# A change to a kernel

A Trainium2 kernel in raw Bass. Each change is traced through the code before it is run; then its result is given, and at the end why.

## The inputs

From the reference program:

~~~python
kernel_name = 'mk_seq_postln_d1_jaxref_r4_426656'
_drawn_inputs = setup_inputs
def setup_inputs(seed: int=0):
    np.random.seed(seed)
    _w = jnp.asarray
    def _L0_attn_setup():
        import jax, jax.numpy as jnp
        import numpy as np
        from jax import lax
        H = 16
        MB = 16
        LR = 1.0
        ROPE_BASE = 10000.0
        LN_EPS = 1e-05
        def _rotate_half(u):
            u1, u2 = jnp.split(u, 2, axis=-1)
            return jnp.concatenate([-u2, u1], axis=-1)
        key = jax.random.key(seed)
        ks = jax.random.split(key, 4)
        B, S, D = (4, 1024, 512)
        x = jax.random.normal(ks[0], (B, S, D), dtype=jnp.float32)
        scale = 1.0 / np.sqrt(D)
        Wk = jax.random.normal(ks[1], (D, D), dtype=jnp.float32) * scale
        Wv = jax.random.normal(ks[2], (D, D), dtype=jnp.float32) * scale
        Wo = jax.random.normal(ks[3], (D, D), dtype=jnp.float32) * scale
        ln_gamma = jnp.ones((D,), dtype=jnp.float32)
        ln_beta = jnp.zeros((D,), dtype=jnp.float32)
        return {'x': x, 'Wk': Wk, 'Wv': Wv, 'Wo': Wo, 'ln_gamma': ln_gamma, 'ln_beta': ln_beta}
    _L0_attn_in = _L0_attn_setup()
    def _L0_ffn_setup():
        import jax, jax.numpy as jnp
        import numpy as np
        H = 512
        E = 8
        TOPK = 2
        I_MOE = 256
        I_SH = 1024
        def _silu_and_mul(gu):
            g, u = jnp.split(gu, 2, axis=-1)
            return jax.nn.silu(g) * u
        key = jax.random.key(seed)
        ks = jax.random.split(key, 6)
        s = lambda *sh: 1.0 / np.sqrt(sh[-2])
        hidden_states = jax.random.normal(ks[0], (2, 256, H), dtype=jnp.float32)
        w_gate = jax.random.normal(ks[1], (H, E), dtype=jnp.float32) * (1.0 / np.sqrt(H))
        w_gate_up = jax.random.normal(ks[2], (E, H, 2 * I_MOE), dtype=jnp.float32) * (1.0 / np.sqrt(H))
        w_down = jax.random.normal(ks[3], (E, I_MOE, H), dtype=jnp.float32) * (1.0 / np.sqrt(I_MOE))
        w_sh_gate_up = jax.random.normal(ks[4], (H, 2 * I_SH), dtype=jnp.float32) * (1.0 / np.sqrt(H))
        w_sh_down = jax.random.normal(ks[5], (I_SH, H), dtype=jnp.float32) * (1.0 / np.sqrt(I_SH))
        return {'hidden_states': hidden_states, 'w_gate': w_gate, 'w_gate_up': w_gate_up, 'w_down': w_down, 'w_sh_gate_up': w_sh_gate_up, 'w_sh_down': w_sh_down}
    _L0_ffn_in = _L0_ffn_setup()
    _d = {'L0_attn_x': _L0_attn_in['x'], 'L0_attn_Wk': _L0_attn_in['Wk'], 'L0_attn_Wv': _L0_attn_in['Wv'], 'L0_attn_Wo': _L0_attn_in['Wo'], 'L0_attn_ln_gamma': _L0_attn_in['ln_gamma'], 'L0_attn_ln_beta': _L0_attn_in['ln_beta'], 'L0_ffn_w_gate': _L0_ffn_in['w_gate'], 'L0_ffn_w_gate_up': _L0_ffn_in['w_gate_up'], 'L0_ffn_w_down': _L0_ffn_in['w_down'], 'L0_ffn_w_sh_gate_up': _L0_ffn_in['w_sh_gate_up'], 'L0_ffn_w_sh_down': _L0_ffn_in['w_sh_down']}
    _x0 = _d['L0_attn_x']
    _d['L0_attn_x'] = jax.random.normal(jax.random.fold_in(jax.random.key(seed), 1), (4, 512, 512), dtype=_x0.dtype)
    del _x0
    return _d
def setup_inputs(seed=0):
    import zlib
    import numpy as np
    out = dict(_drawn_inputs(seed))
    spreads = {'L0_attn_ln_gamma': (1.0, 0.2), 'L0_attn_ln_beta': (0.0, 0.1)}
    factors = {}
    for name, (base, spread) in spreads.items():
        noise = np.random.default_rng([zlib.crc32(name.encode()), seed]).standard_normal(out[name].shape)
        drawn = base * np.exp(spread * noise) if base else spread * noise
        out[name] = jnp.asarray(drawn.astype(out[name].dtype))
    for name, factor in factors.items():
        out[name] = (out[name] * factor).astype(out[name].dtype)
    return out
~~~

## The kernel

This version passes the check below. Parts that the changes do not touch are left out, as marked.

~~~python
from contextlib import ExitStack
import numpy as np
import concourse.bass as bass
from concourse import mybir
F32 = mybir.dt.float32
F32R = mybir.dt.float32r
ALU = mybir.AluOpType
ACT = mybir.ActivationFunctionType
AX = mybir.AxisListType.X
NT = 16
NB = 4
EPS = 1e-5
RT = 23
SLOTS = RT * 256
class Queue:
    def __init__(self, sem):
        self.sem, self.count, self.items, self.seen = sem, 0, [], {}
    def wait(self, *tokens):
        for t in tokens:
            if t is None:
                continue
            sem, value = t
            if self.seen.get(id(sem), 0) < value:
                self.seen[id(sem)] = value
                self.items.append(("w", sem, value))
    def op(self, fn, *tokens, inc=True):
        self.wait(*tokens)
        self.items.append(("i", fn, self.sem if inc else None, 1))
        if inc:
            self.count += 1
            return (self.sem, self.count)
        return None
    def dma(self, out, in_, stream, *tokens):
        self.wait(*tokens)
        stream.count += 16
        self.items.append(("i", lambda e: e.dma_start(out, in_), stream.sem, 16))
        return (stream.sem, stream.count)
# ... lines 38 to 45 left out
class Stream:
    def __init__(self, sem):
        self.sem, self.count = sem, 0
def program(nc, xT, xtok, wkT, wvT, woT, gam, bet, wg, wgu, wd, wsgu, wsd, cosd, sind, maskd, negid, identd, lowd, constd, upd, out):
    ctx = ExitStack()
    with ctx:
        def sem(name):
            return ctx.enter_context(nc.semaphore(name))
        def sb(stack, name, shape, dt=F32):
            return stack.enter_context(nc.sbuf_tensor(name, [128] + shape, dt))
        PE, DV, AC, PO, SP = (Queue(sem(n)) for n in ("s_pe", "s_dve", "s_act", "s_pool", "s_sp"))
# ... lines 57 to 62 stand in the diff
        low = sb(ctx, "low", [8, 8])
        mhalf = sb(ctx, "mhalf", [1])
        st = sb(ctx, "st", [4, 6])
        mv = sb(ctx, "mv", [4, 2])
        rstd = sb(ctx, "rstd", [4, 2])
        d_const = Stream(sem("d_const"))
        t_ident = SP.dma(ident[:], identd, d_const)
        x1d = nc.dram_tensor("x1d", (2048, 512), F32, kind="Internal").ap()
# ... lines 71 to 85 stand in the diff
        t1 = sb(pa, "t1", [512])
        cosT = sb(pa, "cosT", [512])
        sinT = sb(pa, "sinT", [512])
        mask = sb(pa, "mask", [64])
        negi = sb(pa, "negi", [256])
        r = sb(pa, "r", [2, 2, 512])
        za = sb(pa, "za", [2, 256])
        zst = sb(pa, "zst", [4, 2, 2, 32])
        zT = sb(pa, "zT", [512])
        W = [sb(pa, "WA", [256]), sb(pa, "WB", [256])]
        xn = sb(pa, "xn", [512])
        oh = sb(pa, "oh", [4, 128], F32R)
        ol = sb(pa, "ol", [4, 128], F32R)
        xt = sb(pa, "xt", [2, 512])
        xb = sb(pa, "xb", [512])
        bias = sb(pa, "bias", [512])
        betr = sb(pa, "betr", [4, 128])
        x1p = sb(pa, "x1p", [512])
        x1f = sb(pa, "x1f", [4, 128])
# ... lines 105 to 118 stand in the diff
        t_wo = SP.dma(r[:].rearrange("p a b n -> p (a b) n"), chunked(woT), d_wo)
# ... lines 120 to 136 stand in the diff
        tb = (DV.sem, DV.count)
        for k in range(4):
            tbk = DV.op(lambda e, k=k: e.tensor_scalar(betr[:, k, :], betr[:, k, :], bets[:, k:k + 1], None, ALU.mult), tb, t_c2)
        def prepare_wo():
            for k in range(4):
                t = PE.op(lambda e, k=k: e.matmul(bank[6][:], betr[:, k, :], wor[:, k, :], start=(k == 0), stop=(k == 3)),
                          tbk, t_wo, inc=(k == 3))
# ... lines 144 to 148 left out
        free = {i: () for i in range(8)}
        scan_done = {}
        def project(q, u):
            j, hg, par = u % 2, u // 2, q % 2
            b = 4 + u % 2
            n = 0
            for k in range(4):
                for wt, xx, i in ((WH, xh, 0), (WH, xl, 1), (WL, xh, 2)):
                    n += 1
# ... lines 158 to 190 stand in the diff
        rtok = [None, None]
        ztok = [None, None]
        for h in (0, 1):
            t = PE.op(lambda e, h=h: e.matmul(bank[2 + h][:, 0:256], ident[:], negi[:], start=True, stop=False, skip_group_check=True),
                      t_ident, t_c2)
            wtok[h] = AC.op(lambda e, h=h: e.activation(W[h][:], bank[2 + h][:, 0:256], ACT.Copy, scale=-1.0 / 256), t)
        zst_done = {}
        def scan_z(n, h):
            q, par = n // 8, (n // 8) % 2
            last = None
            for pp in range(4):
                hg, bp = 2 * h + pp // 2, pp % 2
                for g in range(4):
                    c0 = hg * 512 + (n % 8) * 64 + bp * 32
                    last = PE.op(lambda e, g=g, c0=c0, pp=pp: e.matmul(
                        bank[h][32 * g:32 * g + 32, pp * 64:pp * 64 + 64], KK[32 * g:32 * g + 32, par, 0, c0:c0 + 32],
                        W[h][32 * g:32 * g + 32, pp * 64:pp * 64 + 64], start=True, stop=True),
                        wtok[h], rtok[h], *(ready[q] if n % 8 == 0 else ()), inc=(pp == 3 and g == 3))
            ztok[h] = last
        def scan_r(n, h):
            par, i = (n // 8) % 2, n // 2
            rr = r[:, i % 2, n % 2, 256 * h:256 * h + 256]
            r4 = rr.rearrange("p (a b e) -> p a b e", a=4, b=2)
            vb = vst[:, par, n % 8, 128 * h:128 * h + 128].rearrange("p (a e) -> p a e", a=4).unsqueeze(2).to_broadcast([128, 4, 2, 32])
            s = DV.op(lambda e: e.tensor_tensor(r4, bank[h][:, 0:256].rearrange("p (a b e) -> p a b e", a=4, b=2), vb, ALU.subtract),
                      ztok[h], zst_done.get(i - 2), *t_wos)
            mb = mask[:].unsqueeze(1).to_broadcast([128, 4, 64])
            r3 = rr.rearrange("p (a c) -> p a c", a=4)
            rtok[h] = DV.op(lambda e: e.tensor_tensor(r3, r3, mb, ALU.mult), s, t_c2)
            rdone[n, h] = rtok[h]
        rdone = {}
        def scan_g(n, h):
            par, i = (n // 8) % 2, n // 2
            for pp in range(4):
                hg, bp = 2 * h + pp // 2, pp % 2
                for g in range(4):
                    c0 = hg * 512 + (n % 8) * 64 + bp * 32
                    last = PE.op(lambda e, g=g, c0=c0, pp=pp: e.matmul(
                        bank[2 + h][32 * g:32 * g + 32, pp * 64:pp * 64 + 64], KK[32 * g:32 * g + 32, par, 1, c0:c0 + 32],
                        r[32 * g:32 * g + 32, i % 2, n % 2, 256 * h + pp * 64:256 * h + pp * 64 + 64],
                        start=False, stop=(n == 31), skip_group_check=True),
                        rtok[h], wtok[h], inc=(pp == 3 and g == 3))
            gdone[n, h] = last
            if n < 31:
                wtok[h] = AC.op(lambda e: e.activation(W[h][:], bank[2 + h][:, 0:256], ACT.Copy, scale=-1.0 / 256), last)
        gdone = {}
        turn = [6]
        def pick():
# ... lines 239 to 246 stand in the diff
        def out_rows(i):
            par = (i // 4) % 2
            rd = (rdone[2 * i, 0], rdone[2 * i, 1], rdone[2 * i + 1, 0], rdone[2 * i + 1, 1])
            for m in range(2):
                rr = r[:, i % 2, m, :].rearrange("p (a b e) -> p a b e", a=8, b=2)
                zz = za[:, m, :].rearrange("p (a e) -> p a e", a=8)
                vv = vst[:, par, (2 * i + m) % 8, :].rearrange("p (a e) -> p a e", a=8)
                a = PO.op(lambda e, rr=rr, zz=zz: e.tensor_tensor(zz, rr[:, :, 0, :], rr[:, :, 1, :], ALU.add), *rd)
                zo = zst[:, :, m, :, :]
                b = PO.op(lambda e, zz=zz, vv=vv, zo=zo: e.tensor_tensor(
                    zo, zz.rearrange("p (g b) e -> p g b e", g=4), vv.rearrange("p (g b) e -> p g b e", g=4), ALU.add),
                    a, state.get("zT"))
# ... lines 259 to 305 stand in the diff
            a = AC.op(lambda e: e.activation(x1f[:].rearrange("p a b -> p (a b)"), bank[b][:], ACT.Copy), t, state.get("R"))
# ... lines 307 to 386 stand in the diff
        ex = sb(ctx, "ex", [NT, 8])
        sel = sb(ctx, "sel", [NT, 8])
        c0 = sb(ctx, "c0", [NT, 8])
        c1 = sb(ctx, "c1", [NT, 8])
        tot = sb(ctx, "tot", [NT, 8])
        pre = sb(ctx, "pre", [NT, 8])
        cmp_ = sb(ctx, "cmp", [NT, 64])
        ce = sb(ctx, "ce", [3, 8])
# ... lines 395 to 404 stand in the diff
        for Q in (PE, DV, AC, PO, SP):
            Q.wait(*ends)
# ... lines 407 to 442 stand in the diff
            for g in range(4):
                t = PE.op(lambda e, g=g: e.transpose(bank[b][:, g * 128:g * 128 + 128], x1[:, i, g * 128:g * 128 + 128], ident[:]),
                          *free[b], inc=(g == 3))
            c = (i % 8) * 128
            free[b] = split(XH[:, :, c:c + 128], XL[:, :, c:c + 128], bank[b][:].rearrange("p (a b) -> p a b", a=4), t, free=(xfree[0],))
            xtok_[i] = free[b]
        xtok_ = {}
        wtoks = {}
        def bc(ap):
            return ap.unsqueeze(2).to_broadcast([128, NT, 8])
        def routing():
# ... lines 454 to 526 left out
            PO.wait(a, t_idx0, t_c3)
            for i in range(NT):
                for j in range(2):
                    d_scat.count += 16
                    PO.items.append(("i", lambda e, i=i, j=j: e.indirect_dma_start(
                        idxd, bass.IndirectOffsetOnAxis(ap=SI[:, j, i:i + 1], axis=0), cst[:, 8 + RT + i:9 + RT + i], None), d_scat.sem, 16))
                if i % 4 == 3:
                    yield
            ti = SP.dma(idxs[0:2 * RT, :], idxd.rearrange("(c p) a -> c (p a)", p=128), d_idx, (d_scat.sem, d_scat.count), eid_tok[0])
# ... lines 536 to 545 left out
        def gather(j):
            PO.wait(wtoks["idx"], state_x1d, xgfree[j % 2])
            s = d_xg[j % 2]
            for h in range(2):
                s.count += 16
                PO.items.append(("i", lambda e, h=h: e.indirect_dma_start(
                    xg[:, j % 2, h, :], None, x1d, bass.IndirectOffsetOnAxis(ap=idxu[:, 2 * j + h:2 * j + h + 1], axis=0)), s.sem, 16))
            gtok[j] = (s.sem, s.count)
        state_x1d = state["x1d"]
        adone, downs = {}, {}
        acc_tok = {}
        sgfree = [None, None]
        lastdown = [None, None]
        state = {"g": 0}
# ... lines 560 to 567 left out
        def gate_up(w, q):
# ... lines 569 to 571 left out
            for fc in range(2):
# ... lines 573 to 575 left out
                for half in range(2):
                    b = 2 * g2 + half
                    n = 0
                    for k in range(4):
                        c = half * 256 + fc * 128
                        for wt, xx in ((GH, XH), (GH, XL), (GL, XH)):
# ... lines 582 to 592 stand in the diff
            p, ap = w % 2, q % 2
            for j in range(4):
                i = 4 * q + j
                b = 4 + j
                n = 0
                for k in range(2):
                    for aa, ww in ((ah, DH), (ah, DL), (al, DH)):
# ... lines 600 to 641 stand in the diff
            toks = []
            for h in range(2):
                b = 4 + h
                for g in range(4):
                    t = PE.op(lambda e, g=g, h=h, b=b: e.transpose(bank[b][:, g * 128:g * 128 + 128], xg[:, p, h, g * 128:g * 128 + 128], ident[:]),
# ... lines 647 to 655 left out
        def gate_up_r(j):
# ... lines 657 to 659 left out
            for fc in range(2):
                toks = []
                for half in range(2):
                    b = 2 * fc + half
                    n = 0
                    for k in range(4):
                        c = half * 256 + fc * 128
                        for wt, xx in ((GH, RH), (GH, RL), (GL, RH)):
# ... lines 668 to 677 stand in the diff
            pw = w % 2
            ys = []
            for h in range(2):
                b = 6 + h
                n = 0
                for k in range(2):
                    for aa, ww in ((ah, DH), (ah, DL), (al, DH)):
# ... lines 685 to 757 stand in the diff
        def _(eng):
            SP.play(eng)
        @block.tensor
        def _(eng):
            PE.play(eng)
        @block.vector
        def _(eng):
            DV.play(eng)
        @block.scalar
        def _(eng):
            AC.play(eng)
        @block.gpsimd
        def _(eng):
# ... lines 771 to 787 left out
def kernel(**inputs):
# ... lines 789 to 806 left out
    for name, a in arrays:
        a = np.ascontiguousarray(a)
        given[f"in_{name}"] = a
        args.append(nc.dram_tensor(f"in_{name}", a.shape, mybir.dt.from_np(a.dtype), kind="ExternalInput").ap())
    args.append(nc.dram_tensor("out_x", (2048, 512), F32, kind="ExternalOutput").ap())
# ... lines 812 to 814 left out
~~~

## The check

Each version is built for the chip and then run in the instruction-level simulator with its race detector on. The run must end, and the outputs must be finite and agree with the reference within bounds. A version can fail by a data race, a semaphore race, a deadlock, NaN or inf, wrong values, a read of memory that it has not written, or a refusal by the build. The simulator fills memory that was never written with NaN and refuses most reads of bytes that still belong to an earlier tile. The race detector takes semaphore waits and drains, with what follows from them, as order. Queue order serves between TensorE's matmuls and transposes, except in the row-tile case below; on another engine it does not order a compute instruction's write after an earlier compute instruction's read, whatever the distance. It also counts as data races, when nothing orders them, two engines on one PSUM bank and 32-partition quadrant, reads included; two matmuls from different row tiles of one tiling mode into one bank and quadrant; and two Pool instructions in which different Q7 cores both read or both write the same 16 partitions, the cores being counted from each operand's start partition. A wait on an engine's compute instruction covers its earlier compute instructions. Most reads of SBUF or PSUM bytes last written under another tensor's name are refused, padding included.

## Change 1, to the kernel above

~~~diff
--- before.py
+++ after.py
@@ -57,6 +57,11 @@
         bank = [ctx.enter_context(nc.psum_tensor(f"bank{i}", [128, 512], F32)) for i in range(8)]
         x1 = sb(ctx, "x1", [NT, 512])
         ident = sb(ctx, "ident", [128])
+        RAW = sb(ctx, "RAW", [2, 4096])
+        GH = sb(ctx, "GH", [2, 4, 512], F32R)
+        GL = sb(ctx, "GL", [2, 4, 512], F32R)
+        xh = sb(ctx, "xh", [4, 512], F32R)
+        xl = sb(ctx, "xl", [4, 512], F32R)
         logits = sb(ctx, "logits", [NT, 8])
         comb = sb(ctx, "comb", [NT, 8])
         zero = sb(ctx, "zero", [SLOTS // 128])
@@ -71,15 +76,62 @@
         idxd = nc.dram_tensor("idxd", (SLOTS, 1), F32, kind="Internal").ap()
         yd = nc.dram_tensor("yd", (SLOTS, 512), F32, kind="Internal").ap()
         d_x1d, d_zero = Stream(sem("d_x1d")), Stream(sem("d_zero"))
+        items = [("sh", n) for n in range(4)] + [("ex", j) for j in range(RT)] + [("sh", n) for n in range(4)]
+        eid = ctx.enter_context(nc.sbuf_tensor("eid", [128, RT], mybir.dt.int32))
+        d_raw = [Stream(sem("d_raw0")), Stream(sem("d_raw1"))]
+        loaded, gdone_, ddone_, gused, dused = {}, {}, {}, {}, {}
+        eid_tok = [None]
+        graw = RAW[:, :, 0:2048].rearrange("p a (k n) -> p a k n", k=4)
+        draw = RAW[:, :, 2048:3072].rearrange("p a (k n) -> p a k n", k=2)
+        DH = xh[:].rearrange("p (a k) n -> p a k n", a=2)
+        DL = xl[:].rearrange("p (a k) n -> p a k n", a=2)
+        def chunked(ap):
+            return ap.rearrange("(k p) n -> p k n", p=128)
+        def load(w):
+            kind, n = items[w]
+            p = w % 2
+            if w < 2:
+                SP.wait(*scan_done[2 + w])
+            else:
+                SP.wait(*gdone_[w - 2], *ddone_[w - 2])
+            if kind == "sh":
+                SP.dma(graw[:, p, :, 0:256], chunked(wsgu[:, n * 256:n * 256 + 256]), d_raw[p])
+                SP.dma(graw[:, p, :, 256:512], chunked(wsgu[:, 1024 + n * 256:1280 + n * 256]), d_raw[p])
+                loaded[w] = SP.dma(draw[:, p, :, :], chunked(wsd[n * 256:n * 256 + 256, :]), d_raw[p])
+            else:
+                SP.wait(eid_tok[0])
+                s = d_raw[p]
+                s.count += 32
+                def both(e):
+                    v = e.value_load(eid[0:1, n:n + 1], min_val=0, max_val=7)
+                    e.dma_start(graw[:, p, :, :], wgu[bass.ds(v, 1), :, :].rearrange("a (k p) n -> p (a k) n", p=128)).then_inc(s.sem, 16)
+                    return e.dma_start(draw[:, p, :, :], wd[bass.ds(v, 1), :, :].rearrange("a (k p) n -> p (a k) n", p=128))
+                SP.items.append(("i", both, s.sem, 16))
+                loaded[w] = (s.sem, s.count)
+        def split_g(w):
+            p = w % 2
+            f = (gused[w - 2],) if w >= 2 else (a_last[0],)
+            out = ()
+            for k in range(0, 4, 2):
+                out += split(GH[:, p, k:k + 2, :], GL[:, p, k:k + 2, :], graw[:, p, k:k + 2, :], loaded[w], free=f)
+            gdone_[w] = out
+        def split_d(w):
+            p = w % 2
+            f = (dused[w - 2],) if w >= 2 else (a_last[0],)
+            a = AC.op(lambda e: e.activation(DH[:, p, :, :], draw[:, p, :, :], ACT.Copy), loaded[w], *f)
+            b = PO.op(lambda e: e.tensor_tensor(DL[:, p, :, :], draw[:, p, :, :], DH[:, p, :, :].bitcast(F32), ALU.subtract), a, loaded[w], *f)
+            ddone_[w] = (a, b)
+        a_last = [None]
+        def split(hi, lo, src, *tokens, free=()):
+            a = AC.op(lambda e: e.activation(hi, src, ACT.Copy), *tokens, *free)
+            b = DV.op(lambda e: e.tensor_tensor(lo, src, hi.bitcast(F32), ALU.subtract), a, *tokens, *free)
+            return a, b
         pa = ExitStack()
-        WH = sb(pa, "WH", [2, 4, 512], F32R)
-        WL = sb(pa, "WL", [2, 4, 512], F32R)
+        WH, WL = GH, GL
         OH = sb(pa, "OH", [4, 512], F32R)
         OL = sb(pa, "OL", [4, 512], F32R)
         xr = sb(pa, "xr", [4, 512])
-        xh = sb(pa, "xh", [4, 512], F32R)
-        xl = sb(pa, "xl", [4, 512], F32R)
-        KK = sb(pa, "KK", [2, 2, 2048])
+        KK = RAW[:].rearrange("p a (b n) -> p a b n", b=2)
         vst = sb(pa, "vst", [2, 8, 256])
         kS = sb(pa, "kS", [512])
         shuf = sb(pa, "shuf", [512])
@@ -105,14 +157,18 @@
         gams = sb(pa, "gams", [4])
         bets = sb(pa, "bets", [4])
         wgs = sb(pa, "wgs", [4, 8])
-        d_x, d_wk, d_wv, d_wo, d_c2 = (Stream(sem(n)) for n in ("d_x", "d_wk", "d_wv", "d_wo", "d_c2"))
+        d_x, d_wo, d_c2 = (Stream(sem(n)) for n in ("d_x", "d_wo", "d_c2"))
+        d_xk = [Stream(sem(f"d_xk{k}")) for k in range(4)]
+        d_wkk = [Stream(sem(f"d_wk{k}")) for k in range(4)]
+        d_wvk = [Stream(sem(f"d_wv{k}")) for k in range(4)]
         d_xt = [Stream(sem("d_xt0")), Stream(sem("d_xt1"))]
         stage = KK[:, 1, :, :]
-        def chunked(ap):
-            return ap.rearrange("(k p) n -> p k n", p=128)
-        t_x = SP.dma(xr[:], chunked(xT[:, 0:512]), d_x)
-        t_wk = SP.dma(stage[:, 0, :].rearrange("p (k n) -> p k n", k=4), chunked(wkT), d_wk)
-        t_wv = SP.dma(stage[:, 1, :].rearrange("p (k n) -> p k n", k=4), chunked(wvT), d_wv)
+        t_x, t_wk, t_wv = [], [], []
+        for k in range(4):
+            t_wk.append(SP.dma(stage[:, 0, 512 * k:512 * k + 512], wkT[128 * k:128 * k + 128, :], d_wkk[k]))
+            t_x.append(SP.dma(xr[:, k, :], xT[128 * k:128 * k + 128, 0:512], d_xk[k]))
+        for k in range(4):
+            t_wv.append(SP.dma(stage[:, 1, 512 * k:512 * k + 512], wvT[128 * k:128 * k + 128, :], d_wvk[k]))
         for dst, src in ((cosT, cosd), (sinT, sind), (mask, maskd), (negi, negid), (gams, gam), (bets, bet),
                          (low[:].rearrange("p a b -> p (a b)"), lowd), (wgs, chunked(wg))):
             t_c2 = SP.dma(dst[:] if dst in (cosT, sinT, mask, negi, gams, bets, wgs) else dst, src, d_c2)
@@ -120,17 +176,12 @@
         t_mh = PO.op(lambda e: e.memset(mhalf[:], -0.5))
         t_z = PO.op(lambda e: e.memset(zero[:], 0.0))
         t_idx0 = SP.dma(idxd.rearrange("(c p) a -> c (p a)", p=SLOTS // 128), zero[:], d_zero, t_z)
-        def split(hi, lo, src, *tokens, free=()):
-            a = AC.op(lambda e: e.activation(hi, src, ACT.Copy), *tokens, *free)
-            b = DV.op(lambda e: e.tensor_tensor(lo, src, hi.bitcast(F32), ALU.subtract), a, *tokens, *free)
-            return a, b
-        xs = {}
+        xs, ws = {}, {}
         for k in range(4):
-            xs[0, k] = split(xh[:, k, :], xl[:, k, :], xr[:, k, :], t_x)
-        ws = {}
-        for j, tok in ((0, t_wk), (1, t_wv)):
-            for k in range(4):
-                ws[j, k] = split(WH[:, j, k, :], WL[:, j, k, :], stage[:, j, 512 * k:512 * k + 512], tok)
+            ws[0, k] = split(WH[:, 0, k, :], WL[:, 0, k, :], stage[:, 0, 512 * k:512 * k + 512], t_wk[k])
+            xs[0, k] = split(xh[:, k, :], xl[:, k, :], xr[:, k, :], t_x[k])
+        for k in range(4):
+            ws[1, k] = split(WH[:, 1, k, :], WL[:, 1, k, :], stage[:, 1, 512 * k:512 * k + 512], t_wv[k])
         t_stage_free = ws[1, 3][1]
         wor = r[:].rearrange("p a b n -> p (a b) n")
         DV.op(lambda e: e.memset(betr[:], 1.0))
@@ -158,33 +209,38 @@
                     t = PE.op(lambda e, k=k, wt=wt, xx=xx, n=n: e.matmul(
                         bank[b][:], wt[:, j, k, hg * 128:hg * 128 + 128], xx[:, k, :], start=(n == 1), stop=(n == 12)),
                         *free[b], *ws[j, k], *xs[q, k], inc=(n == 12))
+            last_proj[0] = t
             kT = KK[:, par, 0, hg * 512:hg * 512 + 512]
             kst = KK[:, par, 1, hg * 512:hg * 512 + 512]
             gone = scan_done.get(q - 2, ())
             if j == 0:
                 a = AC.op(lambda e: e.activation(kS[:], bank[b][:], ACT.Copy), t, *kfree)
                 free[b] = (a,)
-                s = DV.op(lambda e: e.stream_shuffle(shuf[:], kS[:], [(i + 16) % 32 for i in range(32)]), a, *kfree)
                 def v4(ap):
                     return ap.rearrange("p (n b s) -> p n b s", n=8, b=4)
                 def tab(ap):
                     v = ap[:, q * 128:q * 128 + 128].rearrange("p (n s) -> p n s", n=8)
                     return v.unsqueeze(2).to_broadcast([128, 8, 4, 16])
                 p = PO.op(lambda e: e.tensor_tensor(v4(t1[:]), v4(kS[:]), tab(cosT), ALU.mult), a, t_c2, *kfree)
-                s2 = DV.op(lambda e: e.tensor_tensor(v4(shuf[:]), v4(shuf[:]), tab(sinT), ALU.mult), s, t_c2)
-                s3 = DV.op(lambda e: e.tensor_tensor(kT, shuf[:], t1[:], ALU.add), s2, p, t_stage_free, *gone)
-                s4 = DV.op(lambda e: e.transpose(kst, kT), s3, *gone)
-                kfree[:] = [s3]
-                ready[q].append(s4)
+                def rest():
+                    s = DV.op(lambda e: e.stream_shuffle(shuf[:], kS[:], [(i + 16) % 32 for i in range(32)]), a, *kfree)
+                    s2 = DV.op(lambda e: e.tensor_tensor(v4(shuf[:]), v4(shuf[:]), tab(sinT), ALU.mult), s, t_c2)
+                    s3 = DV.op(lambda e: e.tensor_tensor(kT, shuf[:], t1[:], ALU.add), s2, p, t_stage_free, *gone)
+                    s4 = DV.op(lambda e: e.transpose(kst, kT), s3, *gone)
+                    kfree[:] = [s3]
+                    ready[q].append(s4)
             else:
                 vv = vst[:, par, :, 64 * hg:64 * hg + 64]
-                s = DV.op(lambda e: e.transpose(vv, bank[b][:].rearrange("p (n x) -> p n x", n=8)), t, *gone)
-                free[b] = (s,)
-                ready[q].append(s)
+                def rest():
+                    s = DV.op(lambda e: e.transpose(vv, bank[b][:].rearrange("p (n x) -> p n x", n=8)), t, *gone)
+                    free[b] = (s,)
+                    ready[q].append(s)
+            return rest
         kfree = []
+        last_proj = [None]
         ready = {q: [] for q in range(NB + 1)}
         for u in range(8):
-            project(0, u)
+            project(0, u)()
         t_bias, t_wos = prepare_wo()
         free[6] = (t_bias,)
         wtok = [None, None]
@@ -239,8 +295,9 @@
             turn[0] = 13 - turn[0]
             return turn[0]
         state = {}
+        mvfree = {}
         def norm_stats(src, tok, slot):
-            a = DV.op(lambda e: e.bn_stats(st[:, slot, :], src), tok)
+            a = DV.op(lambda e: e.bn_stats(st[:, slot, :], src), tok, mvfree.get(slot))
             b = DV.op(lambda e: e.bn_aggr(mv[:, slot, :], st[:, slot, :]), a)
             c = PO.op(lambda e: e.tensor_scalar(rstd[:, slot, 0:1], mv[:, slot, 1:2], EPS, None, ALU.add), b)
             return PO.op(lambda e: e.tensor_tensor(rstd[:, slot, 1:2], rstd[:, slot, 0:1], mhalf[:], ALU.pow), c, t_mh)
@@ -259,47 +316,57 @@
             zst_done[i] = b
             if i % 4 == 3:
                 scan_done[i // 4] = (b, gdone[2 * i + 1, 0], gdone[2 * i + 1, 1])
-            state["zT"] = DV.op(lambda e: e.transpose(zT[:], zst[:].rearrange("p a b c d -> p (a b c d)")), b, state.get("T1"))
+            state["zst"] = b
+        def zt(i):
+            state["zT"] = DV.op(lambda e: e.transpose(zT[:], zst[:].rearrange("p a b c d -> p (a b c d)")), state["zst"], state.get("T1"))
         def t_one(i):
-            b = pick()
+            b = 6
             for g in range(4):
                 t = PE.op(lambda e, g=g: e.transpose(bank[b][:, g * 128:g * 128 + 128], zT[:, g * 128:g * 128 + 128], ident[:]),
                           state["zT"], *free[b], inc=(g == 3))
             state["T1"] = t
-            p = norm_stats(bank[b][:], t, 0)
-            state["xn"] = DV.op(lambda e: e.tensor_scalar(xn[:], bank[b][:], mv[:, 0, 0:1], rstd[:, 0, 1:2], ALU.subtract, ALU.mult),
-                                p, state.get("T2"))
-            free[b] = (state["xn"],)
+        def stats_one(i):
+            state["n1"] = norm_stats(bank[6][:], state["T1"], 0)
+        def norm_one(i):
+            state["xn"] = DV.op(lambda e: e.tensor_scalar(xn[:], bank[6][:], mv[:, 0, 0:1], rstd[:, 0, 1:2], ALU.subtract, ALU.mult),
+                                state["n1"], state.get("T2"))
+            free[6] = (state["xn"],)
         def t_two(i):
-            b = pick()
+            b = 7
             for g in range(4):
                 t = PE.op(lambda e, g=g: e.transpose(bank[b][:, g * 128:g * 128 + 128], xn[:, g * 128:g * 128 + 128], ident[:]),
                           state["xn"], *free[b], inc=(g == 3))
             state["T2"] = t
-            f = (state["WO"],) if "WO" in state else ()
-            s = split(oh[:].rearrange("p a b -> p (a b)"), ol[:].rearrange("p a b -> p (a b)"), bank[b][:], t, free=f)
-            state["o"] = s
-            free[b] = s
+            hi, src = oh[:].rearrange("p a b -> p (a b)"), bank[b][:]
+            state["oh"] = AC.op(lambda e: e.activation(hi, src, ACT.Copy), t, state.get("WO"))
+        def lo_two(i):
+            lo, hi, src = ol[:].rearrange("p a b -> p (a b)"), oh[:].rearrange("p a b -> p (a b)").bitcast(F32), bank[7][:]
+            state["ol"] = DV.op(lambda e: e.tensor_tensor(lo, src, hi, ALU.subtract), state["oh"], state.get("WO"))
+            free[7] = (state["oh"], state["ol"])
+        def residual(i):
             tx = SP.dma(xt[:, i % 2, :], xtok[i * 128:i * 128 + 128, :], d_xt[i % 2], state.get(("xb", i - 2)))
             state["xb", i] = PO.op(lambda e: e.tensor_tensor(xb[:], xt[:, i % 2, :], bias[:], ALU.add), tx, t_bias, state.get("x1p"))
         def t_wo_(i):
-            b = pick()
+            b = 7
             n = 0
             for k in range(4):
                 for aa, ww in ((oh, OH), (oh, OL), (ol, OH)):
                     n += 1
                     t = PE.op(lambda e, k=k, aa=aa, ww=ww, n=n: e.matmul(bank[b][:], aa[:, k, :], ww[:, k, :], start=(n == 1), stop=(n == 12)),
-                              *state["o"], *t_wos, *free[b], inc=(n == 12))
+                              state["oh"], state["ol"], *t_wos, *free[b], inc=(n == 12))
             state["WO"] = t
-            state["x1p"] = DV.op(lambda e: e.tensor_tensor(x1p[:], bank[b][:], xb[:], ALU.add), t, state["xb", i], state.get("x1"))
-            free[b] = (state["x1p"],)
-            p = norm_stats(x1p[:], state["x1p"], 1)
-            state["x1"] = DV.op(lambda e: e.tensor_scalar(x1[:, i, :], x1p[:], mv[:, 1, 0:1], rstd[:, 1, 1:2], ALU.subtract, ALU.mult), p)
+        def stats_two(i):
+            state["x1p"] = DV.op(lambda e: e.tensor_tensor(x1p[:], bank[7][:], xb[:], ALU.add), state["WO"], state["xb", i], state.get("x1"))
+            free[7] = (state["x1p"],)
+            state["n2"] = norm_stats(x1p[:], state["x1p"], 1)
+        def norm_two(i):
+            state["x1"] = DV.op(lambda e: e.tensor_scalar(x1[:, i, :], x1p[:], mv[:, 1, 0:1], rstd[:, 1, 1:2], ALU.subtract, ALU.mult),
+                                state["n2"])
             x1done[i] = state["x1"]
             state["x1d"] = SP.dma(x1d[i * 128:i * 128 + 128, :], x1[:, i, :], d_x1d, state["x1"])
         x1done = {}
         def t_three(i):
-            b = pick()
+            b = 7
             for g in range(4):
                 t = PE.op(lambda e, g=g: e.transpose(bank[b][:, g * 128:g * 128 + 128], x1[:, i, g * 128:g * 128 + 128], ident[:]),
                           x1done[i], *free[b], inc=(g == 3))
@@ -307,80 +374,73 @@
             free[b] = (a,)
             state["x1f"] = a
         def router(i):
-            b = pick()
+            b = 6
             for k in range(4):
                 t = PE.op(lambda e, k=k: e.matmul(bank[b][:, 0:8], x1f[:, k, :], wgs[:, k, :], start=(k == 0), stop=(k == 3)),
                           state["x1f"], t_c2, *free[b], inc=(k == 3))
             state["R"] = t
             state["lg"] = AC.op(lambda e: e.activation(logits[:, i, :], bank[b][:, 0:8], ACT.Copy), t)
             free[b] = (state["lg"],)
-        def filler(i, slot):
-            q = i // 4
-            if slot == 0:
-                if i >= 1 and i - 1 < NT:
-                    out_rows(i - 1)
-                if 0 <= i - 2 < NT:
-                    t_three(i - 2)
-                if q + 1 < NB:
-                    k = i % 4
-                    if k == 0:
-                        state["xraw"] = SP.dma(xr[:], chunked(xT[:, (q + 1) * 512:(q + 1) * 512 + 512]), d_x, *xs[q, 3])
-            if slot == 1:
-                if i >= 1 and i - 1 < NT:
-                    t_one(i - 1)
-                if 0 <= i - 2 < NT:
-                    router(i - 2)
-            if slot == 2:
-                if i >= 1 and i - 1 < NT:
-                    t_two(i - 1)
-            if slot == 3:
-                if i >= 1 and i - 1 < NT:
-                    t_wo_(i - 1)
-            if q + 1 < NB and i < NT:
-                u = (i % 4) * 4 + slot
-                if u == 2:
-                    for k in range(4):
-                        xs[q + 1, k] = split(xh[:, k, :], xl[:, k, :], xr[:, k, :], state["xraw"], free=(state["xfree"],))
-                if u >= 4 and u % 3 != 0 or u == 15:
-                    if units:
-                        project(q + 1, units.pop(0))
-                if u == 15:
-                    while units:
-                        project(q + 1, units.pop(0))
-        for i in range(NT + 2):
-            if i % 4 == 0:
-                units = list(range(8))
-                state["xfree"] = (PE.sem, PE.count)
-            for m in range(2):
-                n = 2 * i + m
-                if n < 32:
-                    scan_z(n, 0)
-                    scan_r(n, 0)
-                    scan_z(n, 1)
-                    scan_r(n, 1)
-                filler(i, 2 * m)
-                if n < 32:
-                    scan_g(n, 0)
-                    scan_g(n, 1)
-                filler(i, 2 * m + 1)
+        STAGES = [(3, False, out_rows), (4, False, zt), (5, True, t_one), (6, False, stats_one), (8, False, residual),
+                  (7, False, norm_one), (8, True, t_two), (9, False, lo_two), (10, True, t_wo_), (11, False, stats_two),
+                  (12, False, norm_two), (13, True, t_three), (15, True, router)]
+        UNIT_SLOTS = (3, 4, 7, 8, 9, 11, 12, 13)
+        later = []
+        def split_x(q, k, tok):
+            a = AC.op(lambda e: e.activation(xh[:, k, :], xr[:, k, :], ACT.Copy), tok, last_unit[0])
+            b = DV.op(lambda e: e.tensor_tensor(xl[:, k, :], xr[:, k, :], xh[:, k, :].bitcast(F32), ALU.subtract), a, tok, last_unit[0])
+            xs[q, k] = (a, b)
+        def slot(n):
+            q, loc = n // 16, n % 16
+            if q + 1 < NB:
+                if loc in (0, 1):
+                    if loc == 0:
+                        last_unit[0] = (PE.sem, PE.count)
+                    for k in (0, 1) if loc == 0 else (2, 3):
+                        split_x(q + 1, k, xraw[q + 1])
+                if loc == 3 and q + 2 < NB:
+                    xraw[q + 2] = SP.dma(xr[:], chunked(xT[:, (q + 2) * 512:(q + 2) * 512 + 512]), d_x, *xs[q + 1, 3], *xs[q + 1, 2])
+            for fn in later:
+                fn()
+            later[:] = []
+            todo = [(pe, fn, (n - d) // 4) for d, pe, fn in STAGES if (n - d) % 4 == 0 and 0 <= (n - d) // 4 < NT]
+            for pe, fn, i in todo:
+                if not pe:
+                    fn(i)
+            for pe, fn, i in todo:
+                if pe:
+                    fn(i)
+            if q + 1 < NB and loc in UNIT_SLOTS:
+                later.append(project(q + 1, UNIT_SLOTS.index(loc)))
+            if n == 52:
+                load(0)
+            if n == 56:
+                a_last[0] = last_proj[0]
+                split_g(0)
+                split_d(0)
+        last_unit = [None]
+        xraw = {1: SP.dma(xr[:], chunked(xT[:, 512:1024]), d_x, *(t for k in range(4) for t in xs[0, k]))}
+        for n in range(4 * NT + 16):
+            step, half = n // 2, n % 2
+            if step < 32:
+                if half == 0:
+                    for h in (0, 1):
+                        scan_z(step, h)
+                        scan_r(step, h)
+                else:
+                    for h in (0, 1):
+                        scan_g(step, h)
+            slot(n)
         ends = [(Q.sem, Q.count) for Q in (PE, DV, AC, PO)]
         pa.close()
         XH = sb(ctx, "XH", [4, 1024], F32R)
         XL = sb(ctx, "XL", [4, 1024], F32R)
-        graw = sb(ctx, "graw", [2, 4, 512])
-        draw = sb(ctx, "draw", [2, 2, 512])
-        GH = sb(ctx, "GH", [2, 4, 512], F32R)
-        GL = sb(ctx, "GL", [2, 4, 512], F32R)
-        DH = sb(ctx, "DH", [2, 2, 512], F32R)
-        DL = sb(ctx, "DL", [2, 2, 512], F32R)
         ah = sb(ctx, "ah", [2, 2, 512], F32R)
         al = sb(ctx, "al", [2, 2, 512], F32R)
         sg = sb(ctx, "sg", [2, 512])
         xg = sb(ctx, "xg", [2, 2, 512])
         RH = sb(ctx, "RH", [2, 4, 256], F32R)
         RL = sb(ctx, "RL", [2, 4, 256], F32R)
-        yb = sb(ctx, "yb", [4, 512])
-        ya = [xg[:, 0, :, :], xg[:, 1, :, :]]
         cst = sb(ctx, "cst", [8 + RT + NT])
         ups = sb(ctx, "ups", [256])
         pr = sb(ctx, "pr", [NT, 8])
@@ -395,10 +455,8 @@
         red = sb(ctx, "red", [3, NT])
         WW = sb(ctx, "WW", [2, NT])
         SI = ctx.enter_context(nc.sbuf_tensor("SI", [128, 2, NT], mybir.dt.uint32))
-        eid = ctx.enter_context(nc.sbuf_tensor("eid", [128, RT], mybir.dt.int32))
         idxs = sb(ctx, "idxs", [128])
         idxu = ctx.enter_context(nc.sbuf_tensor("idxu", [128, 2 * RT], mybir.dt.uint32))
-        d_raw = [Stream(sem("d_raw0")), Stream(sem("d_raw1"))]
         d_xg = [Stream(sem("d_xg0")), Stream(sem("d_xg1"))]
         d_ya = [Stream(sem("d_ya0")), Stream(sem("d_ya1"))]
         d_out, d_idx, d_scat, d_y = (Stream(sem(n)) for n in ("d_out", "d_idx", "d_scat", "d_y"))
@@ -407,36 +465,6 @@
         free = {i: () for i in range(8)}
         t_c3 = SP.dma(cst[:], constd, d_c2)
         t_c3 = SP.dma(ups[:], upd, d_c2)
-        items = [("sh", n) for n in range(4)] + [("ex", j) for j in range(RT)] + [("sh", n) for n in range(4)]
-        loaded, wdone, used = {}, {}, {}
-        eid_tok = [None]
-        def load(w):
-            kind, n = items[w]
-            p = w % 2
-            f = wdone.get(w - 2, ())
-            if kind == "sh":
-                SP.dma(graw[:, p, :, 0:256], chunked(wsgu[:, n * 256:n * 256 + 256]), d_raw[p], *f)
-                SP.dma(graw[:, p, :, 256:512], chunked(wsgu[:, 1024 + n * 256:1280 + n * 256]), d_raw[p])
-                loaded[w] = SP.dma(draw[:, p, :, :], chunked(wsd[n * 256:n * 256 + 256, :]), d_raw[p])
-            else:
-                SP.wait(eid_tok[0], *f)
-                s = d_raw[p]
-                s.count += 32
-                def both(e):
-                    v = e.value_load(eid[0:1, n:n + 1], min_val=0, max_val=7)
-                    e.dma_start(graw[:, p, :, :], wgu[bass.ds(v, 1), :, :].rearrange("a (k p) n -> p (a k) n", p=128)).then_inc(s.sem, 16)
-                    return e.dma_start(draw[:, p, :, :], wd[bass.ds(v, 1), :, :].rearrange("a (k p) n -> p (a k) n", p=128))
-                SP.items.append(("i", both, s.sem, 16))
-                loaded[w] = (s.sem, s.count)
-        def split_w(w):
-            p = w % 2
-            f = (used[w - 2],) if w >= 2 else ()
-            out = ()
-            for k in range(0, 4, 2):
-                out += split(GH[:, p, k:k + 2, :], GL[:, p, k:k + 2, :], graw[:, p, k:k + 2, :], loaded[w], free=f)
-            a = AC.op(lambda e: e.activation(DH[:, p, :, :], draw[:, p, :, :], ACT.Copy), loaded[w], *f)
-            b = PO.op(lambda e: e.tensor_tensor(DL[:, p, :, :], draw[:, p, :, :], DH[:, p, :, :].bitcast(F32), ALU.subtract), a, loaded[w], *f)
-            wdone[w] = out + (a, b)
         xfree = [None]
         def turn_x(i):
             b = 4 + i % 2
@@ -582,11 +610,12 @@
                             n += 1
                             t = PE.op(lambda e, b=b, k=k, c=c, wt=wt, xx=xx, n=n: e.matmul(
                                 bank[b][:], wt[:, p, k, c:c + 128], xx[:, k, qc:qc + 512], start=(n == 1), stop=(n == 12)),
-                                *free[b], *wdone[w], *(t2 for i in range(4 * q, 4 * q + 4) for t2 in xtok_[i]), inc=(n == 12))
+                                *free[b], *gdone_[w], *(t2 for i in range(4 * q, 4 * q + 4) for t2 in xtok_[i]), inc=(n == 12))
                     toks.append(t)
                 out += act_part(2 * g2, 2 * g2 + 1, g2, 512, toks[0], toks[1], ah[:, ap, fc, :], al[:, ap, fc, :], (lastdown[ap],))
                 extra()
             adone[w, q] = out
+            gused[w] = t
             if items[w][1] == 3:
                 xfree[0] = t
         def down(w, q):
@@ -600,42 +629,41 @@
                         n += 1
                         t = PE.op(lambda e, b=b, k=k, j=j, aa=aa, ww=ww, n=n: e.matmul(
                             bank[b][:], aa[:, ap, k, j * 128:j * 128 + 128], ww[:, p, k, :], start=(n == 1), stop=(n == 6)),
-                            *adone[w, q], *free[b], inc=(n == 6))
+                            *adone[w, q], *ddone_[w], *free[b], inc=(n == 6))
                 d = DV.op(lambda e, b=b, i=i: e.tensor_tensor(x1[:, i, :], bank[b][:], x1[:, i, :], ALU.add),
                           t, acc_tok.get(i), xtok_[i][1], state_x1d)
                 acc_tok[i] = d
                 free[b] = (d,)
-                if w >= 4 and items[w][1] == 3 or (w == 3 and False):
-                    finals.append(i)
             lastdown[ap] = t
-            used[w] = t
-        finals = []
+            dused[w] = t
         route = routing()
         pull = [True]
         def extra():
             if pull[0]:
                 pull[0] = next(route, "end") != "end"
-        load(0)
         load(1)
-        split_w(0)
-        for i in range(8):
+        for i in range(4):
             turn_x(i)
         seq = [(w, q) for w in range(4) for q in (0, 1)]
         for n, (w, q) in enumerate(seq):
             gate_up(w, q)
+            if n == 0:
+                for i in range(4, 8):
+                    turn_x(i)
+                split_g(1)
+                split_d(1)
             if n:
                 down(*seq[n - 1])
-            if q == 0:
-                split_w(w + 1) if w + 1 < 4 else None
-            else:
-                if w + 2 < 4:
-                    load(w + 2)
+            if q == 0 and w and w + 1 < 4:
+                split_g(w + 1)
+                split_d(w + 1)
+            if q == 0 and w + 2 < 4:
+                load(w + 2)
         while pull[0]:
             extra()
         load(4)
         load(5)
-        split_w(4)
-        down(*seq[-1])
+        split_g(4)
         rdone_, ydone = {}, {}
         def turn_r(j):
             p = j % 2
@@ -668,10 +696,11 @@
                             n += 1
                             t = PE.op(lambda e, b=b, k=k, c=c, wt=wt, xx=xx, n=n: e.matmul(
                                 bank[b][:, 0:256], wt[:, pw, k, c:c + 128], xx[:, p, k, :], start=(n == 1), stop=(n == 12)),
-                                *free[b], *wdone[w], *rdone_[j], inc=(n == 12))
+                                *free[b], *gdone_[w], *rdone_[j], inc=(n == 12))
                     toks.append(t)
                 out += act_part(2 * fc, 2 * fc + 1, fc, 256, toks[0], toks[1], ah[:, p, fc, 0:256], al[:, p, fc, 0:256], (lastdown[p],))
             rfree[p] = t
+            gused[w] = t
             adone[w] = out
         def down_r(j):
             w, p = 4 + j, j % 2
@@ -685,73 +714,89 @@
                         n += 1
                         t = PE.op(lambda e, b=b, k=k, h=h, aa=aa, ww=ww, n=n: e.matmul(
                             bank[b][:], aa[:, p, k, h * 128:h * 128 + 128], ww[:, pw, k, :], start=(n == 1), stop=(n == 6)),
-                            *adone[w], *free[b], inc=(n == 6))
+                            *adone[w], *ddone_[w], *free[b], inc=(n == 6))
                 yslot = 2 * (j % 2) + h
-                a = AC.op(lambda e, b=b, yslot=yslot: e.activation(yb[:, yslot, :], bank[b][:], ACT.Copy), t, yfree.get(yslot))
+                yv = RAW[:, j % 2, 3072 + 512 * h:3584 + 512 * h]
+                a = AC.op(lambda e, b=b, yv=yv: e.activation(yv, bank[b][:], ACT.Copy), t, yfree.get(yslot))
                 free[b] = (a,)
                 s = j * 256 + h * 128
-                yfree[yslot] = SP.dma(yd[s:s + 128, :], yb[:, yslot, :], d_yy[yslot], a)
+                yfree[yslot] = SP.dma(yd[s:s + 128, :], yv, d_yy[yslot], a)
             lastdown[p] = t
-            used[w] = t
+            dused[w] = t
         yfree = {}
         d_yy = [Stream(sem(f"d_y{k}")) for k in range(4)]
         turn_r(0)
-        for j in range(RT):
-            gate_up_r(j)
-            split_w(5 + j)
-            if j + 1 < RT:
-                turn_r(j + 1)
+        down(*seq[-1])
+        split_d(4)
+        for j in range(RT + 1):
+            if j < RT:
+                if j + 1 < RT:
+                    turn_r(j + 1)
+                if j + 5 < len(items):
+                    split_g(j + 5)
+                gate_up_r(j)
+            if j >= 1:
+                down_r(j - 1)
+            if j < RT:
+                split_d(j + 5)
+                load(j + 6)
             if 4 <= j < 12:
                 turn_x(8 + j - 4)
-            down_r(j)
-            if j + 6 < len(items):
-                load(j + 6)
         t_y = tuple((s.sem, s.count) for s in d_yy)
-        yfree2 = [None, None]
         ytok = {}
-        d_g2 = d_ya
         def fetch(i):
             p = i % 2
             PO.wait(wtoks["SI"], yfree2[p], *t_y)
-            s = d_g2[p]
+            s = d_ya[p]
             for j in range(2):
                 s.count += 16
                 PO.items.append(("i", lambda e, j=j: e.indirect_dma_start(
                     xg[:, p, j, :], None, yd, bass.IndirectOffsetOnAxis(ap=SI[:, j, i:i + 1], axis=0)), s.sem, 16))
             ytok[i] = (s.sem, s.count)
-        def finish(i):
-            p, s = i % 2, i % 4
-            a = DV.op(lambda e: e.scalar_tensor_tensor(out=x1[:, i, :], in0=xg[:, p, 0, :], scalar=WW[:, 0, i:i + 1], in1=x1[:, i, :],
-                                                      op0=ALU.mult, op1=ALU.add), ytok[i], acc_tok[i], wtoks["WW"])
-            a = DV.op(lambda e: e.scalar_tensor_tensor(out=x1[:, i, :], in0=xg[:, p, 1, :], scalar=WW[:, 1, i:i + 1], in1=x1[:, i, :],
-                                                      op0=ALU.mult, op1=ALU.add), a)
+        def join(i):
+            p = i % 2
+            a = acc_tok.get(i)
+            for j in range(2):
+                a = DV.op(lambda e, j=j: e.scalar_tensor_tensor(out=x1[:, i, :], in0=xg[:, p, j, :], scalar=WW[:, j, i:i + 1], in1=x1[:, i, :],
+                                                               op0=ALU.mult, op1=ALU.add), ytok[i], a, wtoks["WW"], xtok_[i][1], state_x1d)
+            acc_tok[i] = a
             yfree2[p] = a
             if i + 2 < NT:
                 fetch(i + 2)
-            t = norm_stats(x1[:, i, :], a, s)
-            f = DV.op(lambda e: e.tensor_scalar(x1[:, i, :], x1[:, i, :], mv[:, s, 0:1], rstd[:, s, 1:2], ALU.subtract, ALU.mult), t)
-            return SP.dma(out[i * 128:i * 128 + 128, :], x1[:, i, :], d_out, f)
+        def finish(tiles):
+            ts = [norm_stats(x1[:, i, :], acc_tok[i], i % 4) for i in tiles]
+            for i, t in zip(tiles, ts):
+                s = i % 4
+                f = DV.op(lambda e, i=i, s=s: e.tensor_scalar(x1[:, i, :], x1[:, i, :], mv[:, s, 0:1], rstd[:, s, 1:2], ALU.subtract, ALU.mult), t)
+                mvfree[s] = f
+                last = SP.dma(out[i * 128:i * 128 + 128, :], x1[:, i, :], d_out, f)
+            return last
         yfree2 = [xgfree[0], xgfree[1]]
         fetch(0)
         fetch(1)
         base = 4 + RT
         seq = [(base + n, q) for n in range(4) for q in (2, 3)]
+        joined = list(range(NT))
         for n, (w, q) in enumerate(seq):
             gate_up(w, q)
             if n:
                 down(*seq[n - 1])
-                if n >= 2 and n < 6:
-                    finish(2 * n - 4)
-                    finish(2 * n - 3)
-            if q == 2 and w + 1 < len(items):
-                split_w(w + 1)
-            if q == 3 and w + 2 < len(items):
+            if n >= 1:
+                for _ in range(3):
+                    if joined:
+                        join(joined.pop(0))
+            if n == 3:
+                finish(range(0, 4))
+            if n == 5:
+                finish(range(4, 8))
+            if q == 2 and w + 1 < len(items) and w >= base + 1 or (n == 0):
+                split_g(w + 1)
+                split_d(w + 1)
+            if q == 2 and w + 2 < len(items):
                 load(w + 2)
-        for i in range(8, 12):
-            finish(i)
+        finish(range(8, 12))
         down(*seq[-1])
-        for i in range(12, 16):
-            last_out = finish(i)
+        last_out = finish(range(12, 16))
         SP.wait(last_out)
         block = ctx.enter_context(nc.Block())
         @block.sync
~~~

### Trace

1. Hunks in order.
 - New top-level `RAW`, `GH`, `GL`, `xh`, `xl`.
 - `items`, `eid`, `d_raw`, `load`, `split` move up. `graw`/`draw` become views of `RAW`, `DH`/`DL` of `xh`/`xl`, `WH, WL = GH, GL`, and `KK` a view of `RAW`.
 - Input loads are cut per chunk, on `d_xk`, `d_wkk`, `d_wvk`.
 - `project` returns a deferred `rest`.
 - `norm_stats` gains `mvfree`.
 - `filler` becomes `STAGES` over slots 0..79. Bank 6 takes `t_one`/`router`; bank 7 takes `t_two`/`t_wo_`/`t_three`. Weight item 0 is prefetched at slots 52 and 56.
 - `split_w`, `wdone`, `used` become `split_g`/`split_d`, `gdone_`/`ddone_`, `gused`/`dused`.
 - The expert loop runs `down_r` one trip late; `yb` becomes `RAW[:, :, 3072:4096]`.
 - `finish` is split into `join` and a group `finish`.

2. Space. Attention phase: `WH`, `WL`, `xh`, `xl`, `KK` (16384+16384+8192+8192+32768 B) only change stack; `eid` adds 92 B. Top level is about 116920 B: x1 32768, RAW 32768, GH+GL 32768, xh+xl 16384, the rest 2232. The `pa` tensors come to 89504 B. The total is 206424 B, against about 208 KiB usable by the Trainium skill's SBUF page. In the second phase, graw 16384 + draw 8192 + yb 8192 equals RAW, and DH+DL equals xh+xl. Space closes.

3. Does `load(0)` at slot 52 overwrite live keys? It writes `RAW[:, 0, 0:3072]`, which is `KK[:, 0, 0, :]` and part of `KK[:, 0, 1, :]`, parity 0, last used by q=2. It waits on `scan_done[2]`, set in `out_rows(11)` at slot 47. That token holds `gdone[23, 0]` and `gdone[23, 1]`, and TensorE's earlier scans are covered by them. The DVE writes of those keys precede `scan_z`, which waits on `ready[2]`. Steps 24..31 use parity 1. `load(1)` waits on `scan_done[3]`. Closed.

4. `split_g(0)` at slot 56 writes `GH[:, 0]`, once `WH[:, 0]`. `f` is `a_last[0]`, the last projection, `project(3, 7)` at slot 32+13=45. The same token guards `DH[:, 0]`, which is `xh[:, 0:2]`, and the Pool write of `DL`. PE itself waited for the earlier `xs` and `ws` writes, so the change of writer from DVE to Pool on `xl` is ordered too. The views stay under one tensor name, so the stale-name rule is not touched.

5. Deferred `rest`. Units go out at slots 3,4,7,8,9,11,12,13, each `rest` at the start of the next slot.
 - Bank 5 units u=1,3,5,7 are at 4,8,11,13. `free[5]` is set at 5, 9, 12, always before the next use.
 - For u=0,2,4,6 at 3,7,9,12, `kfree` is set at 4,8,10,13. The next unit's AC and Pool writes of `kS` and `t1` wait for `s3`, which follows both readers.
 - The last `rest` is at slot 14, and `scan_z` for the next q starts at 16, so `ready` is complete.
 - `gone` for project(2) at slot 19 needs `scan_done[0]`, set at 15; project(3) at 35 needs `scan_done[1]`, set at 31. Present. Stage bytes in parity 1 are still guarded by `t_stage_free`.

6. Input pieces. `split_x` at loc 0 and 1 waits on `last_unit[0]`, a PE count after every projection of q. The reload of `xr` at loc 3 waits on `xs[q + 1, 3]` and `[q + 1, 2]`, issued after chunks 0 and 1 on the same engines. `d_x` has one transfer in flight each time.

7. Could `za` be overwritten while Pool still reads it, now that `zt` is a slot later? `out_rows(i)` is at 4i+3 and `zt(i)` at 4i+4, waiting on the Pool add. `scan_r` of step 2i+3 follows at 4i+6 on DVE. `out_rows(i+1)` waits on `rdone[2i+3]`, which therefore covers `zt(i)` and the Pool read. `zst` is guarded by `state.get("zT")`, and `zT` by T1. Closed by `*rd`.

8. Banks 6 and 7, by slot mod 4.
 - Bank 6: `t_one` 1, `stats_one` 2, `norm_one` 3, then `router` 3 (non-PE stages run first). `norm_one` sets `free[6]` to `xn`; `router` waits and sets it to `lg`; `t_one` waits on that.
 - Bank 7: `t_two` 0, `lo_two` 1, `t_three` 1, `t_wo_` 2, `stats_two` 3. `lo_two` sets `free[7]` to both readers before `t_three`; `t_three` leaves its ACT read; `t_wo_` waits; `stats_two` sets `x1p`. The DVE read in `lo_two` waits on `state["oh"]`, so ACT and DVE do not share bank 7 at once.

9. Statistics without `mvfree` in the attention phase. Slot 0: `bn_stats(i+1)` waits on T1(i+1), whose PE op waits on `free[6]`, hence on `xn(i)`, the last reader of `mv` and `rstd`. Slot 1: `x1p(i+1)` waits on `state.get("x1")`. `xn` waits T2, `xb` waits `x1p`, `oh`/`ol` wait WO, `x1f` waits R. All the tokens exist when used: for example T2(i-1) at 4i+4 before `norm_one(i)` at 4i+7.

10. First shared pass. n=0: gate_up(0,0), turn_x 4..7, split 1, load(2) on `gdone_[0]` and `ddone_[0]`. n=2: gate_up(1,0), down(0,1), split 2 on `gused[0]` and `dused[0]`, load(3). n=4: split 3. Then load(4), load(5), `split_g(4)`, `turn_r(0)`, down(3,1), `split_d(4)` on `dused[2]`. gate_up(0,0) needs only tiles 0..3, which are turned. The routing body is left out, but its calls through `extra()` remain.

11. Expert loop. j=0: turn_r(1), split_g(5), gate_up_r(0), split_d(5) on `dused[3]`, load(6). j=1: split_g(6) on `gused[4]`, gate_up_r(1), down_r(0), split_d(6) on `dused[4]`, load(7). j=22: split_g(27), whose load was at j=21; split_d(27); load(28). j=23: only down_r(22). `ah` of parity p waits on `lastdown[p]`, from `down_r(j - 2)`, issued a trip earlier. Is `rfree` still right with `turn_r(j + 1)` ahead of `gate_up_r(j)`? The other parity was last read by `gate_up_r(j - 1)`, already issued. The wait itself is in left-out lines.

12. `yv` uses bytes 3072..4095 of each parity, outside `graw` and `draw`, and waits on `yfree`. Each `load` waits for the ACT, DVE and Pool readers through `gdone_` and `ddone_`. All 5888 rows of `yd` are written before `fetch`, by `t_y`.

13. Tail. n=0: split 28 on `gused[26]`, `dused[26]`; load(29). n=2: split 29, load(30). n=4: split 30. Joins: 0-2, 3-5, 6-8, 9-11, 12-14, 15. finish(0..3) at n=3 and finish(4..7) at n=5 follow their joins. finish(8..11) follows down(30,2) at n=7, and the last group follows down(30,3). `join` waits on `acc_tok`, `xtok_` and `state_x1d`, then publishes `acc_tok`, so joins and downs of one tile are chained. `mvfree[s]` orders reuse of `mv`, `st` and `rstd`.

14. Deadlock: each wait names a count already issued in one common trace order, so no cycle arises. Lambdas capture function locals or defaults; the later rebinding of `state` and `free` does not reach them.

15. No fault is left. The riskiest access is the prefetch into `RAW` and `GH` inside the attention phase, closed by `SP.wait(*scan_done[2 + w])` and `a_last[0] = last_proj[0]`. The forecast is a pass, with some doubt for the left-out helpers.

Verdict before the run: it passes the check (chance of passing: 86 in 100).

### Result

The version passed the check.

## Why change 1 passed

A near version read memory that it had not written, or went out of bounds:

~~~text
RuntimeError: Attempt to read data for sbuf tensor vst (id: 25) accessed memory that's partially uninitialized
~~~

From that version to this one:

~~~diff
--- before.py
+++ after.py
@@ -385,5 +385,5 @@
                   (7, False, norm_one), (8, True, t_two), (9, False, lo_two), (10, True, t_wo_), (11, False, stats_two),
                   (12, False, norm_two), (13, True, t_three), (15, True, router)]
-        UNIT_SLOTS = (3, 4, 7, 8, 11, 12, 14, 15)
+        UNIT_SLOTS = (3, 4, 7, 8, 9, 11, 12, 13)
         later = []
         def split_x(q, k, tok):
~~~

The tightest place is the handover of the next block's values. `project` now returns `rest`, and `later.append(project(q + 1, UNIT_SLOTS.index(loc)))` leaves it to the next slot. For odd units, `rest` holds the DVE transpose that writes `vst` and its token for `ready[q]`. The main loop emits `scan_z` and `scan_r` before `slot(n)`.

With `UNIT_SLOTS = (3, 4, 7, 8, 9, 11, 12, 13)`, unit 7 is issued at position 13 and its `rest` at 14. `scan_z(8, 0)` comes at slot 16, so `ready[1]` is full. `scan_z` waits on it at `n % 8 == 0`, and `scan_r` waits on `ztok[h]`, which carries that order to `vst`.

The near version ended with 14 and 15. Its unit 7 was deferred to slot 16, where the scans of step 8 are emitted first. Unit 7 writes columns 192 to 255 of `vst` at parity 1; `scan_r(8, 1)` reads columns 128 to 255, half of them not yet written. That fits "partially uninitialized" for `vst`. The message does not name the reading instruction, so this one is likely. The deciding rule, that unwritten memory may as a rule not be read, comes from the check and the message; the order comes from the code.

On a chip. No chip run of this version is shown, and a pass in the simulator leaves that open.

The trace in hindsight. The forecast was right. Step 5 decided it: "The last `rest` is at slot 14, and `scan_z` for the next q starts at 16, so `ready` is complete." This is the point that the near version broke, although step 15 ranked the weight prefetch as riskier.

Step 12 is false in "Each `load` waits for the ACT, DVE and Pool readers through `gdone_` and `ddone_`": loads 0 and 1 take the `w < 2` branch and wait on `scan_done[2 + w]`, as step 3 says. Its "bytes 3072..4095" is false too: 3072 to 4095 are fp32 columns of `RAW`, which are bytes 12288 to 16383 of each parity; that they lie outside `graw` and `draw` holds.

The space total of 206424 recounts correctly. Step 11 rested on left-out lines for the wait on `rfree`, and step 10 for the routing body; the pass settles both for the simulator.

To carry over. When part of a pipelined unit is deferred to the next slot, add that delay to the last unit's slot and compare it with the first consumer, counting whether the loop emits consumers before the deferred work.
